# A change to a kernel

A Trainium2 kernel in raw Bass. Each change is traced through the code before it is run; then its result is given, and at the end why.

## The inputs

From the reference program:

~~~python
kernel_name = 'mk_flamingo_gated_d4_seqx_r8_c0e18e'
~~~

The reference program's inputs, by name, type and shape:

~~~text
x: float32 [16, 128, 128]
ctx_1024: float32 [16, 77, 128]
fside_SxS2_0: float32 [128, 77]
g_xattn: float32 [4]
g_ffn: float32 [4]
L0_xattn_W1: float32 [8, 8]
L0_xattn_W2: float32 [128, 128]
L0_ffn_Wqkv: float32 [6, 128, 3072]
L0_ffn_q_scale: float32 [6, 64]
L0_ffn_k_scale: float32 [6, 64]
L0_ffn_Wo: float32 [6, 1024, 128]
L0_ffn_ln_g: float32 [6, 128]
L0_ffn_ln_b: float32 [6, 128]
L0_ffn_W1: float32 [6, 128, 682]
L0_ffn_b1: float32 [6, 682]
L0_ffn_W2: float32 [6, 341, 128]
L0_ffn_b2: float32 [6, 128]
L1_xattn_ln_scale: float32 [128]
L1_xattn_ln_bias: float32 [128]
L1_xattn_Wq: float32 [128, 512]
L1_xattn_Wkv: float32 [128, 1024]
L1_xattn_Wo: float32 [512, 128]
L1_ffn_gate_w: float32 [8, 128]
L1_ffn_gate_up_proj: float32 [8, 128, 256]
L1_ffn_down_proj: float32 [8, 128, 128]
L2_xattn_Wqkv: float32 [384, 128]
L2_xattn_bqkv: float32 [384]
L2_xattn_Wo: float32 [128, 128]
L2_xattn_bo: float32 [128]
L2_ffn_Wg_s: float32 [256, 128]
L2_ffn_Wu_s: float32 [256, 128]
L2_ffn_Wd_s: float32 [128, 256]
L2_ffn_Wg: float32 [8, 256, 128]
L2_ffn_Wu: float32 [8, 256, 128]
L2_ffn_Wd: float32 [8, 128, 256]
L2_ffn_Wr: float32 [8, 128]
L2_ffn_rb: float32 [8]
L3_xattn_Wq: float32 [128, 512]
L3_xattn_Wkv: float32 [128, 1024]
L3_xattn_null_kv: float32 [2, 64]
L3_xattn_ln_q_g: float32 [512]
L3_xattn_ln_q_b: float32 [512]
L3_xattn_ln_out_g: float32 [512]
L3_xattn_ln_out_b: float32 [512]
L3_xattn_Wout: float32 [512, 128]
L3_ffn_Wr: float32 [128, 8]
L3_ffn_br: float32 [8]
L3_ffn_W1: float32 [8, 128, 512]
L3_ffn_b1: float32 [8, 512]
L3_ffn_W2: float32 [8, 512, 128]
L3_ffn_b2: float32 [8, 128]
~~~

## The kernel

This version passes the check below. Parts that the changes do not touch are left out, as marked.

~~~python
from contextlib import ExitStack
import numpy as np
import concourse.bass as bass
from concourse import mybir
F32 = mybir.dt.float32
BF16 = mybir.dt.bfloat16
U32 = mybir.dt.uint32
ALU = mybir.AluOpType
ACT = mybir.ActivationFunctionType
AX = mybir.AxisListType
B, S, D, M = 16, 128, 128, 77
G = 2
IT = B // G
DEPTH, LH, LD = 6, 16, 64
QK_SCALE = 8.0
INNER = LH * LD
HID = int(D * 4 * 2 / 3)
# ... lines 18 to 21 left out
E1, E2, E3 = 8, 9, 8
EH2 = 256
FF3 = 512
# ... lines 25 to 27 left out
def constants():
# ... lines 29 to 39 left out
    scale = (base[None] ** power[:, None]).astype(np.float32)
    two = lambda a: np.concatenate([a, a], 1)
    cos, sin, scale = two(np.cos(f)), two(np.sin(f)), two(scale)
# ... lines 43 to 60 left out
def program(nc, dram, out):
    ctx = ExitStack()
    with ctx:
        def sb(name, shape, dt=F32):
            return ctx.enter_context(nc.sbuf_tensor(name, list(shape), dt))
        def sem(name):
            return ctx.enter_context(nc.semaphore(name))
        def pair(name, shape, dt=F32):
            return [sb(f"{name}{s}", shape, dt) for s in range(G)]
        X = sb("X", [S, B, D])
        Y = sb("Y", [S, B, D])
        ident, shift = sb("ident", [S, S]), sb("shift", [S, S])
# ... lines 73 to 81 left out
        gates = sb("gates", [S, 2, 4])
        eps_col, neghalf = sb("eps_col", [S, 1]), sb("neghalf", [S, 2 * LH])
# ... lines 84 to 91 left out
        LW = 3 * INNER + INNER + 2 * HID + 3 * D + D
        lw = [sb(f"lw{p}", [D, LW]) for p in range(2)]
# ... lines 94 to 119 left out
        moe3_r, moe3_rb = small[:, 1056:1064], small[:, 1064:1072]
        bo2, bvb = sb("bo2", [S, D]), sb("bvb", [D, S])
        xw = pair("xw", [S, D])
# ... lines 123 to 126 left out
        area = pair("area", [128, 5 * 2 * INNER + LH * (LD + 1) + 12 * 128])
        K2 = 2 * INNER
        def part(s, at, n, p=128):
            return area[s][0:p, at:at + n]
        bufs = range(G)
# ... lines 132 to 134 left out
        QKT = [part(s, 4 * K2, K2) for s in bufs]
# ... lines 136 to 159 left out
        acc = [part(s, 1024, D) for s in bufs]
        quad_at = [(q % G, 4096 + 2048 * (q // G)) for q in range(B // 4)]
        XQ, XNQ, XNTQ = ([part(s, at + 512 * k, 512) for s, at in quad_at] for k in range(3))
# ... lines 163 to 165 left out
        XNT = part(0, 2048, B * D).rearrange("p (b d) -> p b d", d=D)
        LG, PR, LEFT, RW = (part(1, 2048 + 128 * k, B * 8).rearrange("p (b e) -> p b e", e=8) for k in range(4))
        BEST, PLACE = (part(1, 2560 + 16 * k, B) for k in range(2))
        Q3 = [part(s, 0, 512) for s in bufs]
        Q3T = [part(s, 512, 512).rearrange("p (c n) -> p c n", n=S) for s in bufs]
        K3 = [part(s, 1024, 4 * KEYS3).rearrange("p (c n) -> p c n", n=KEYS3) for s in bufs]
        C3 = [part(s, 1336, 4 * 65).rearrange("p (c e) -> p c e", e=65) for s in bufs]
        K3T = [part(s, 1600, 512, KEYS3) for s in bufs]
        V3 = [part(s, 2112, 8 * 65, KEYS3).rearrange("p (h e) -> p h e", e=65) for s in bufs]
        O3 = [part(s, 2632, 512) for s in bufs]
        O3T = [part(s, 3144, 512).rearrange("p (c n) -> p c n", n=S) for s in bufs]
        K3E = [part(s, 3656, 4 * KEYS3).rearrange("p (c n) -> p c n", n=KEYS3) for s in bufs]
# ... lines 178 to 189 stand in the diff
        o_st, o_mv, o_ve, o_rs, o_gain = (pair(n, [S, k]) for n, k in (("o_st", 6), ("o_mv", 2), ("o_ve", 1), ("o_rs", 1), ("o_gain", 1)))
        w_st, w_mv = sb("w_st", [D, 6]), sb("w_mv", [D, 2])
# ... lines 192 to 204 stand in the diff
        lw_loaded = [sem("lw_loaded0"), sem("lw_loaded1")]
        late_loaded = sem("late_loaded")
        ctx_loaded = [sem("ctx_loaded0"), sem("ctx_loaded1")]
        expert_loaded = [sem(f"expert_loaded{j}") for j in range(4)]
        stored = sem("stored")
        consts_cast, tables_ready, gates_ready = sem("consts_cast"), sem("tables_ready"), sem("gates_ready")
        table_link, late_prep = sem("table_link"), sem("late_prep")
        v_ones = sem("v_ones")
        x_updated, ffn_done, ffn_gated = sem("x_updated"), sem("ffn_done"), sem("ffn_gated")
        xw_ready, ln_stats, ln_mean, ln_var, ln_rstd = (sem(n) for n in ("xw_ready", "ln_stats", "ln_mean", "ln_var", "ln_rstd"))
        x_normed, xnT_ps, xnT_ready = sem("x_normed"), sem("xnT_ps"), sem("xnT_ready")
        ln2_stats, ln2_mean, ln2_var, ln2_rstd, x_normed2 = (sem(n) for n in ("ln2_stats", "ln2_mean", "ln2_var", "ln2_rstd", "x_normed2"))
        k_ps, v_ps, q_ps, kT_ready, v_ready, kx_ready, qT_ready = (sem(n) for n in ("k_ps", "v_ps", "q_ps", "kT_ready", "v_ready", "kx_ready", "qT_ready"))
# ... lines 218 to 220 left out
        strip_pT, xb_ready, vb_ps = sem("strip_pT"), sem("xb_ready"), sem("vb_ps")
        l_y, l_xsT_ps, l_xsT, l_qk_ps, l_sq, l_ss, l_ssf, l_ln, l_rn, l_qkn, l_rb, l_rsum, l_vm = (
            sem("l_" + n) for n in ("y", "xsT_ps", "xsT", "qk_ps", "sq", "ss", "ssf", "ln", "rn", "qkn", "rb", "rsum", "vm"))
        l_qkT_ps, l_qkT, l_v_ps, l_v, l_sc_ps, l_max, l_shift, l_exp, l_pT_ps, l_pT, l_pv_ps, l_rc, l_o = (
            sem("l_" + n) for n in ("qkT_ps", "qkT", "v_ps", "v", "sc_ps", "max", "shift", "exp", "pT_ps", "pT", "pv_ps", "rc", "o"))
        l_oT_ps, l_oT, l_att_ps, l_y1, l_yb, l_sh_ps, l_st, l_mv, l_ve, l_rs, l_xn, l_xnT_ps, l_xnT = (
            sem("l_" + n) for n in ("oT_ps", "oT", "att_ps", "y1", "yb", "sh_ps", "st", "mv", "ve", "rs", "xn", "xnT_ps", "xnT"))
        l_gate_ps, l_gelu, l_hid, l_ff_ps = (sem("l_" + n) for n in ("gate_ps", "gelu", "hid", "ff_ps"))
        m_link, m_gu_ps, m_silu, m_act, m_dn_ps, m_acc = (
            sem("m_" + n) for n in ("link", "gu_ps", "silu", "act", "dn_ps", "acc"))
# ... lines 231 to 237 stand in the diff
            sem("t_" + n) for n in ("v", "k", "klink", "kshift", "kexp", "kT_ps", "kT", "c_ps", "c"))
        t_qvar, t_qrs, t_qg, t_qshift, t_qexp, t_qT_ps, t_qT, t_o_ps, t_olink, t_ovar, t_ors, t_oT_ps, t_oT, t_y_ps = (
            sem("t_" + n) for n in ("qvar", "qrs", "qg", "qshift", "qexp", "qT_ps", "qT", "o_ps", "olink", "ovar", "ors", "oT_ps", "oT", "y_ps"))
        LN0, LNY, LN1, LN1F, LN2, LN2F, LN3, LN3F = (16 * i for i in range(8))
        NB = {LN0: 0, LN1: 16, LN2: 32, LN3: 48}
        NX = {LN1: 0, LN3: 16}
        def nth(base, it, s, per=1, k=0):
            return base * per + (it * G + s) * per + k + 1
# ... lines 246 to 260 left out
        QUADS = B // 4
# ... lines 262 to 265 left out
        CHOOSE = 14
        MOE = [
            dict(ln=LN1F, n=0, groups=[[0, 1], [2, 3], [4, 5], [6, 7]], experts=E1, shared=0, gu=gu1, down=lambda e: [moe1_d[:, e, :]],
                 r=moe1_r[:, :], prob=ACT.Exp, links=CHOOSE + 14, before=2, link0=0, group0=0, expert0=0, gate=gates[:, 1, 1:2]),
            dict(ln=LN2F, n=1, groups=[[e] for e in range(E2)], experts=E2, shared=1, gu=gu2,
                 down=lambda e: [moe2_d[:, e, c, :] for c in range(2)], r=moe2_r, prob=ACT.Sigmoid, links=CHOOSE + 2, before=1,
                 link0=CHOOSE + 14, group0=B * 4, expert0=B * E1, gate=gates[:, 1, 2:3]),
        ]
        GROUPS, EXPERTS = B * (4 + E2), B * (E1 + E2)
        def in_pairs(engine, halves):
# ... lines 276 to 279 left out
            halves((1, IT - 1), (0, IT - 1))
            halves(None, (1, IT - 1))
        def in_threes(engine, stages, behind_first=None):
            stages((0, 0), None, None)
            if behind_first:
                behind_first()
            stages((1, 0), (0, 0), None)
            with engine.Fori(0, IT - 1) as it:
                stages((0, it + 1), (1, it), (0, it))
# ... lines 289 to 308 stand in the diff
                self.l = lp * 2 + p
                self.it = lp * (2 * IT) + p * IT + pr
        def local_transformer(engine, halves, prepare=None, done=None):
            def layer(p, lp, last, last_pair=False):
                with engine.Fori(0, IT - 1) as pr:
# ... lines 314 to 332 left out
        def _(sp):
            def load(dst, name, done):
                sp.dma_start(dst, dram[name]).then_inc(done, 16)
            def context(a, s, b):
                sp.dma_start(ctxT[s][:, :], dram["ctxT"][:, b, :]).then_inc(ctx_loaded[s], 16)
# ... lines 338 to 361 left out
            def contexts(a):
                with sp.Fori(0, IT - 1) as it:
                    for s in range(G):
                        sp.wait_ge(v_ps, nth(16 * a, it, s))
                        context(a, s, it * G + s + G)
            behind = [(dst[:, :], dram[name], w1_loaded) for dst, name in (
# ... lines 368 to 378 left out
            def middle_values(s, w):
                sp.wait_ge(l_v, nth(0, w.it, s, 2, 1))
                for odd in range(2):
                    at = 64 * odd
                    sp.dma_start(LVM[s][at:at + 32, :, :], LV[s][at:at + 32, 1, :, :]).then_inc(l_vm, 16)
                    sp.dma_start(LVM[s][at + 32:at + 64, :, :], LV[s][at + 32:at + 64, 0, :, :]).then_inc(l_vm, 16)
            def halves(a, b):
                if a: middle_values(*a)
# ... lines 387 to 393 left out
            for dst, name in ((moe2_g, "moe2_g"), (moe2_u, "moe2_u"), (w2, "w2"), (w3, "w3"), (w3o, "w3o")):
                load(dst, name, late_loaded)
            load(moe2_d, "moe2_d", late_loaded)
            load(side[:, :], "side", late_loaded)
            for dst, name in ((og, "og"), (ob, "ob"), (bqkv, "bqkv"), (nullk, "nullk"), (moe2_r, "moe2_r"), (moe3_r, "moe3_r")):
                load(dst, name, late_loaded)
            for dst, name in ((qg, "qg"), (qb, "qb"), (moe2_rb, "moe2_rb"), (moe3_rb, "moe3_rb"), (bo2[:, :], "bo2")):
                sp.dma_start(dst, dram[name].partition_broadcast(128)).then_inc(late_loaded, 16)
            contexts(2)
            first_contexts(3)
# ... lines 404 to 433 stand in the diff
                pe.wait_ge(ready, n)
                nc.tensor.transpose(ps[s][:, 0, 0:S], xn[s][:, :], ident[:, :]).then_inc(xnT_ps, 1)
            def attention(a, i):
                H, dv, C, HB, OB = a["H"], a["dv"], a["C"], a["HB"], a["OB"]
                no = NB[a["ln"]]
                def keys(s, it):
                    pe.wait_ge(ctx_loaded[s], 16 * (IT * i + it + 1))
                    pe.wait_ge(x_updated, nth(a["ln"], it, s))
                    for c in range(C):
                        last = nc.tensor.matmul(ps[s][:, 2, c * M:(c + 1) * M], a["wk"][:, c * 128:(c + 1) * 128],
                                                ctxT[s][:, :], start=True, stop=True)
                    last.then_inc(k_ps, 1)
                def values(s, it):
                    nc.tensor.matmul(ps[s][0:M, 3, 0:H * dv], ctxT[s][:, :], a["wv"], start=True, stop=True).then_inc(v_ps, 1)
# ... lines 448 to 510 left out
            def strip_attention(a, i):
                no, ln = NB[a["ln"]], a["ln"]
                def keys(s, it):
                    pe.wait_ge(ctx_loaded[s], 16 * (IT * i + it + 1))
                    nc.tensor.matmul(ps_kt, a["wk"], ctxT[s][:, :], start=True, stop=True).then_inc(k_ps, 1)
                def values(s, it):
                    pe.wait_ge(x_updated, nth(ln, it, s))
                    nc.tensor.matmul(ps_v, ctxT[s][:, :], a["wv"], start=True, stop=True).then_inc(v_ps, 1)
# ... lines 519 to 556 left out
                def stages(a, b, c):
# ... lines 558 to 572 left out
            def tokens_T(s, w):
                pe.wait_ge(l_y, nth(0, w.it, s))
                nc.tensor.transpose(ps[s][:, 0, 0:S], xw[s][:, :], ident[:, :]).then_inc(l_xsT_ps, 1)
# ... lines 576 to 587 left out
            def values(s, w, j):
                pe.wait_ge(l_qkT, nth(0, w.it, s, 4, keys_first(2 + j)))
                heads = wqkv[w.p][:, K2:K2 + INNER].rearrange("p (c k e) -> p c k e", k=2, e=LD)
                for odd in range(2):
                    last = nc.tensor.matmul(ps[s][64 * odd:64 * odd + 64, 2 + j, :].rearrange("p (c e) -> p c e", e=LD),
                                            xsT[s][:, 64 * j:64 * j + 64], heads[:, :, odd, :], start=True, stop=True)
                last.then_inc(l_v_ps, 1)
            def near_keys(s, c, odd, n):
                keys = QKT[s][64 * odd:64 * odd + 64, INNER + c * S:INNER + (c + 1) * S]
# ... lines 597 to 623 left out
            def probs_values(s, w, m):
# ... lines 625 to 629 left out
                for c in range(4):
                    for n in range(4):
                        for odd in range(2):
                            rows, out_rows = slice(64 * odd, 64 * odd + 64), slice(32 * n, 32 * n + 32)
                            at = (4 * m + c) * S + 32 * n
# ... lines 635 to 659 left out
            def up(s, w, value):
                if not value:
                    pe.wait_ge(l_xnT, nth(0, w.it, s))
                for c, (lo, hi) in enumerate(HC):
                    at = lo if value else HID + lo
# ... lines 665 to 667 left out
            def down(s, w):
                for c, (lo, hi) in enumerate(HC):
                    pe.wait_ge(l_hid, nth(0, w.it, s, 3, c))
                    last = nc.tensor.matmul(ps[s][:, 0, 128:256], hidT[s][0:hi - lo, c, :], wff2[w.p][0:hi - lo, c, :],
                                            start=(c == 0), stop=(c == 2))
                last.then_inc(l_ff_ps, 1)
# ... lines 674 to 705 left out
            def quad_T(n, q):
                pe.wait_ge(r_norm, n * QUADS + q + 1)
                for c in range(4):
                    last = nc.tensor.transpose(ps[q % G][:, 2 * (q // G), c * S:(c + 1) * S], XNQ[q][:, c * D:(c + 1) * D], ident[:, :])
                last.then_inc(r_T_ps, 1)
            def mixture(m):
# ... lines 712 to 733 left out
                def down(s, it, g):
# ... lines 735 to 744 left out
                    last.then_inc(m_dn_ps, 1)
                def halves(a, b):
                    for g in range(NG):
                        if b: down(*b, g)
                        if b and g + 2 < NG: gates_ups(*b, g + 2)
# ... lines 750 to 757 stand in the diff
                def values(s, it):
                    follow(pe, t_v, nth(0, it, s) - 1)
                    nc.tensor.matmul(ps3_v, ctxT[s][:, :], w3[:, 2, :], start=True, stop=True).then_inc(v_ps, 1)
                def normed_T(s, it):
                    pe.wait_ge(t_k, G + nth(0, it, s))
                    pe.wait_ge(x_normed, nth(NB[LN3], it, s))
                    nc.tensor.transpose(ps3_xnT, xn[s][:, :], ident[:, :]).then_inc(xnT_ps, 1)
                def queries(s, it):
                    follow(pe, t_qg, nth(0, it, s) - 1)
# ... lines 767 to 799 left out
                def outputs_T(s, it):
                    pe.wait_ge(o_ready, nth(48, it, s))
                    for c in range(4):
                        last = nc.tensor.transpose(ps3_T[:, c * S:(c + 1) * S], O3[s][:, c * 128:(c + 1) * 128], ident[:, :])
                    last.then_inc(t_oT_ps, 1)
                def project(s, it, products_held):
                    pe.wait_ge(t_c, products_held)
                    pe.wait_ge(t_oT, nth(0, it, s))
# ... lines 808 to 863 stand in the diff
            local_transformer(pe, halves)
            pe.wait_ge(ffn_gated, 1)
            pe.wait_ge(w1_loaded, 160)
            attention(XA[1], 1)
            mixture(MOE[0])
            pe.wait_ge(late_loaded, 288)
            pe.wait_ge(late_prep, 3)
            nc.tensor.matmul(ps_y, bvb[:, :], w2[:, 3, :], start=True, stop=True).then_inc(vb_ps, 1)
# ... lines 872 to 878 stand in the diff
                return nc.scalar.activation(dst, src, ACT.Identity if kw else ACT.Copy, **kw)
            def attention(a, i):
                H, dv, C, HB, no = a["H"], a["dv"], a["C"], a["HB"], NB[a["ln"]]
                def keys(s, it):
                    act.wait_ge(k_ps, nth(16 * i, it, s))
                    copy(XKT[s][:, 0:C * M], ps[s][:, 2, 0:C * M]).then_inc(kT_ready, 1)
                def values(s, it):
                    act.wait_ge(v_ps, nth(16 * i, it, s))
                    copy(heads4(XV[s][:, 0:H * (dv + 1)], dv + 1)[:, :, 0:dv],
                         ps[s][0:M, 3, 0:H * dv].rearrange("p (h e) -> p h e", e=dv)).then_inc(v_ready, 1)
# ... lines 889 to 920 left out
            def strip_attention(a, i):
                no = NB[a["ln"]]
                def keys(s, it):
                    act.wait_ge(k_ps, nth(16 * i, it, s))
                    kw = dict(bias=bqkv[:, 1:2]) if i == 2 else {}
                    copy(XKT[s][:, 0:M], ps_kt, **kw).then_inc(kT_ready, 1)
                def values(s, it):
                    act.wait_ge(v_ps, nth(16 * i, it, s))
                    copy(XVS[s].rearrange("p (g k x) -> p g k x", g=4, k=4)[:, :, :, 0:8],
                         ps_v.rearrange("p (g k e) -> p g k e", g=4, k=4)).then_inc(v_ready, 1)
# ... lines 931 to 944 left out
                def stages(a, b, c):
# ... lines 946 to 970 left out
            def values(s, w, j):
                act.wait_ge(l_v_ps, nth(0, w.it, s, 2, j))
                copy(LV[s][:, j, :, 0:LD], ps[s][:, 2 + j, :].rearrange("p (c e) -> p c e", e=LD)).then_inc(l_v, 1)
# ... lines 974 to 995 left out
            def gelu(s, w):
                act.wait_ge(l_gate_ps, nth(0, w.it, s, 2, 0))
                for c, (lo, hi) in enumerate(HC):
                    nc.scalar.activation(geluT[s][0:hi - lo, c, :], ps[s][0:hi - lo, 1, c * S:(c + 1) * S], ACT.Gelu,
                                         bias=lcol[w.p][0:hi - lo, 5 + c:6 + c]).then_inc(l_gelu, 1)
# ... lines 1001 to 1031 left out
            def quads_T(n):
                for q in range(QUADS):
                    act.wait_ge(r_T_ps, n * QUADS + q + 1)
                    copy(XNTQ[q], ps[q % G][:, 2 * (q // G), :]).then_inc(r_T, 1)
# ... lines 1036 to 1043 left out
                def halves(a, b):
                    for g in range(NG):
                        if b and g + 2 < NG: silu(*b, g + 2)
                        if a and g + 2 >= NG: silu(*a, g + 2 - NG)
                in_pairs(act, halves)
            def linear_attention():
# ... lines 1050 to 1052 left out
                def keys(s, it):
                    act.wait_ge(k_ps, nth(48, it, s))
                    copy(K3[s][:, :, 0:M], ps3_k).then_inc(t_k, 1)
                def values(s, it):
                    act.wait_ge(v_ps, nth(48, it, s))
                    copy(V3[s][0:M, :, 0:64], ps3_v.rearrange("p (h e) -> p h e", e=64)).then_inc(t_v, 1)
# ... lines 1059 to 1071 left out
                def query_exponentials(s, it):
                    act.wait_ge(t_qshift, nth(0, it, s))
                    nc.scalar.activation(Q3[s], Q3[s], ACT.Exp).then_inc(t_qexp, 1)
                def queries_T(s, it):
                    act.wait_ge(t_qT_ps, nth(0, it, s))
                    copy(Q3T[s].rearrange("p c n -> p (c n)"), ps3_T).then_inc(t_qT, 1)
# ... lines 1078 to 1106 stand in the diff
            strip_attention(XA[0], 0)
            act.wait_ge(v_ones, 4)
            local_transformer(act, halves)
            act.wait_ge(w1_loaded, 160)
            act.wait_ge(v_ones, 6)
            attention(XA[1], 1)
            mixture(MOE[0])
            act.wait_ge(late_prep, 2)
            act.wait_ge(v_ones, 8)
# ... lines 1116 to 1122 stand in the diff
                for q in range(QUADS):
                    pool.wait_ge(r_mean, n * QUADS + q + 1)
                    pool.tensor_tensor(VEQ[q], MVQ[q][:, :, 1], eps_col[:, 0:1].to_broadcast([S, 4]), ALU.add).then_inc(r_var, 1)
                    pool.wait_ge(r_var, n * QUADS + q + 1)
                    pool.tensor_tensor(RSQ[q], VEQ[q], neghalf[:, 0:4], ALU.pow).then_inc(r_rstd, 1)
            def inverse_std(base, s, it):
                pool.wait_ge(ln_mean, nth(NB[base], it, s))
                pool.tensor_tensor(ve[s][:, :], mv[s][:, 1:2], eps_col[:, :], ALU.add).then_inc(ln_var, 1)
# ... lines 1131 to 1147 left out
                def halves(a, b):
                    if a:
                        inverse_std(ln, *a)
                        second_inverse_std(*a)
                        spread_keys(*a)
                in_pairs(pool, halves)
            def strip_attention(a, i):
# ... lines 1155 to 1167 left out
                def stages(a, b, c):
# ... lines 1169 to 1199 left out
            def token_std(s, w):
                pool.wait_ge(l_mv, nth(0, w.it, s))
                pool.tensor_tensor(ve[s][:, :], mv[s][:, 1:2], eps_col[:, :], ALU.add).then_inc(l_ve, 1)
                pool.wait_ge(l_ve, nth(0, w.it, s))
                pool.tensor_tensor(rs[s][:, :], ve[s][:, :], neghalf[:, 0:1], ALU.pow).then_inc(l_rs, 1)
# ... lines 1205 to 1218 left out
            def linear_attention():
# ... lines 1220 to 1234 left out
                def tokens_normed(s, it):
                    pool.wait_ge(x_normed, nth(NB[LN3], it, s))
# ... lines 1237 to 1247 left out
                def stages(a, b, c):
# ... lines 1249 to 1278 left out
            for s in range(G):
                pool.wait_ge(ffn_gated, 1)
                pool.memset(XV[s], 1.0).then_inc(v_ones, 1)
            attention(XA[1], 1)
            quad_inverse_stds(1)
            for s in range(G):
                pool.wait_ge(x_updated, G + LN2)
                pool.memset(XVS[s], 0.0).then_inc(v_ones, 1)
# ... lines 1287 to 1293 stand in the diff
            def quad_norms(n, normed_sequence, behind=None):
                def statistics(q):
                    V.tensor_scalar(XQ[q].rearrange("p (b d) -> p b d", d=D), X[:, q * 4:q * 4 + 4, :], 1.0, None, ALU.mult).then_inc(r_x, 1)
                    for c in range(4):
                        last = V.bn_stats(STQ[q][:, c * 6:(c + 1) * 6], X[:, q * 4 + c, :])
                    last.then_inc(r_stats, 1)
                def means(q):
                    dve.wait_ge(r_stats, n * QUADS + q + 1)
# ... lines 1302 to 1322 left out
            def normed_columns(q, c):
                return XNQ[q][:, c * D:(c + 1) * D]
            def keep_T(n, q):
                dve.wait_ge(r_T, n * QUADS + q + 1)
                V.tensor_scalar(XNT[:, q * 4:q * 4 + 4, :], XNTQ[q].rearrange("p (b d) -> p b d", d=S), 1.0, None, ALU.mult).then_inc(r_kept, 1)
# ... lines 1328 to 1340 left out
            def attention(a, i):
# ... lines 1342 to 1384 left out
                def residual(s, it):
                    dve.wait_ge(y_ps, nth(16 * i, it, s))
                    V.scalar_tensor_tensor(X[:, it * G + s, :], ps[s][:, 3, 0:D], a["gate"], xw[s][:, :],
                                           ALU.mult, ALU.add).then_inc(x_updated, 1)
# ... lines 1389 to 1415 left out
            def strip_attention(a, i):
# ... lines 1417 to 1442 left out
                def residual(s, it):
# ... lines 1444 to 1449 left out
                def stages(a, b, c):
# ... lines 1451 to 1567 left out
            def mixture(m):
# ... lines 1569 to 1571 left out
                def behind(q):
                    keep_T(m["n"], q)
                    dve.wait_ge(r_lg_ps, quads + q + 1)
                    V.tensor_scalar(LG[:, q * 4:q * 4 + 4, :], ps[q % G][:, 1 + 2 * (q // G), 0:32].rearrange("p (b e) -> p b e", e=8),
                                    1.0, None, ALU.mult).then_inc(r_kept, 1)
# ... lines 1577 to 1647 left out
                def residual(s, it):
                    dve.wait_ge(m_acc, m["expert0"] + nth(0, it, s, m["experts"], m["experts"] - 1))
                    V.scalar_tensor_tensor(X[:, it * G + s, :], acc[s], m["gate"], X[:, it * G + s, :], ALU.mult, ALU.add).then_inc(x_updated, 1)
                def halves(a, b):
                    if a: taken(*a)
                    if b:
                        for g in range(NG):
                            product(*b, g)
                            if g: weighted(*b, g - 1)
                        weighted(*b, NG - 1)
                        residual(*b)
                in_pairs(dve, halves)
            def linear_attention():
# ... lines 1661 to 1689 left out
                def output_stats(s, it):
                    dve.wait_ge(o_ready, nth(48, it, s))
                    V.bn_stats(o_st[s][:, :], O3[s]).then_inc(t_olink, 1)
                    dve.compute_val(nth(0, it, s, 2, 0))
                    dve.wait_ge(x_loaded, 16)
                    dve.wait_ge(t_olink, nth(0, it, s, 2, 0))
                    V.bn_aggr(o_mv[s][:, :], o_st[s][:, :]).then_inc(t_olink, 1)
                def residual(s, it):
                    dve.wait_ge(t_gain, nth(0, it, s))
# ... lines 1699 to 1718 stand in the diff
                    V.tensor_tensor(w3o, w3o, og[:, :, None].to_broadcast([128, 4, D]), ALU.mult).then_inc(t_prep, 1)
                    dve.wait_ge(t_prep_ps, 2)
                    V.tensor_tensor(w3o, w3o, ps[1][:, 2, None, 0:D].to_broadcast([128, 4, D]), ALU.subtract).then_inc(t_prep, 1)
                dve.wait_ge(v_ones, 12)
                V.bn_stats(w_st[:, :], w3[:, 0, :]).then_inc(t_prep_link, 1)
                dve.wait_ge(t_prep_link, 1)
# ... lines 1725 to 1757 stand in the diff
            dve.wait_ge(x_loaded, 16)
            dve.wait_ge(w0_loaded, 112)
            dve.wait_ge(gates_ready, 1)
            V.tensor_copy(ident_b[:, :], ident[:, :]).then_inc(consts_cast, 1)
# ... lines 1762 to 1764 left out
            dve.wait_ge(x_updated, G + LNY)
# ... lines 1766 to 1775 left out
            V.tensor_tensor(side[:, :], side[:, :], side[:, :], ALU.add).then_inc(late_prep, 1)
            V.tensor_scalar(bq_s, bqkv[:, 0:1], 8 ** -0.5, None, ALU.mult).then_inc(late_prep, 1)
            V.tensor_scalar(bvb[:, :], bqkv[:, 2:3].to_broadcast([D, S]), 1.0, None, ALU.mult).then_inc(late_prep, 1)
            dve.wait_ge(vb_ps, 1)
            V.tensor_tensor(bo2[:, :], ps_y, bo2[:, :], ALU.add).then_inc(late_prep, 1)
            dve.wait_ge(late_prep, 4)
            V.tensor_scalar(bo2[:, :], bo2[:, :], gates[:, 0, 2:3], None, ALU.mult).then_inc(late_prep, 1)
# ... lines 1783 to 1789 stand in the diff
    col = lambda v: v.reshape(-1, 1)
    row = lambda v: v.reshape(1, -1)
    d = dict(constants())
# ... lines 1793 to 1807 left out
    for i, (lo, hi) in enumerate(HC):
# ... lines 1809 to 1839 left out
def kernel(**inputs):
# ... lines 1841 to 1844 left out
    dram = {k: nc.dram_tensor(f"in_{k}", v.shape, mybir.dt.from_np(v.dtype), kind="ExternalInput").ap() for k, v in arrays.items()}
# ... lines 1846 to 1849 left out
~~~

## The check

Each version is built for the chip and then run in the instruction-level simulator with its race detector on. The run must end, and the outputs must be finite and agree with the reference within bounds. A version can fail by a data race, a semaphore race, a deadlock, NaN or inf, wrong values, a read of memory that it has not written, or a refusal by the build. The simulator fills memory that was never written with NaN and refuses most reads of bytes that still belong to an earlier tile.

## Change 1, to the kernel above

~~~diff
--- before.py
+++ after.py
@@ -178,12 +178,17 @@
         XB3 = [part(s, 3968, D) for s in bufs]
         SQ3 = [part(s, 4096, 512) for s in bufs]
         EW = 2 * FF3 + 4 + D
-        place = [(j % G, 3 * K2 + (j // G) * EW) for j in range(4)]
-        F1 = [part(s, at, FF3) for s, at in place]
-        F2 = [part(s, at + FF3, FF3).rearrange("p (c n) -> p c n", n=D) for s, at in place]
-        FB1 = [part(s, at + 2 * FF3, 4) for s, at in place]
-        FB2 = [part(s, at + 2 * FF3 + 4, D) for s, at in place]
-        F1T = [part(s, 3 * K2 + 2 * EW, FF3).rearrange("p (c n) -> p c n", n=S) for s in bufs]
+        homes = [area[b % G][:, 4608 + b // G * EW:4608 + (b // G + 1) * EW] if b < 12 else lw[0][:, (b - 12) * EW:(b - 11) * EW]
+                 for b in range(B)]
+        F1 = [t[:, 0:FF3] for t in homes]
+        F2 = [t[:, FF3:2 * FF3].rearrange("p (c n) -> p c n", n=D) for t in homes]
+        FB1 = [t[:, 2 * FF3:2 * FF3 + 4] for t in homes]
+        FB2 = [t[:, 2 * FF3 + 4:EW] for t in homes]
+        F1T = [part(s, 4608 + 6 * EW, FF3).rearrange("p (c n) -> p c n", n=S) for s in bufs]
+        XE3 = xw
+        XNT3 = lw[1][:, 0:B * D].rearrange("p (b d) -> p b d", d=D)
+        e_st, e_mv, e_ln, e_rs = (pair(n, [S, k]) for n, k in (("e_st", 6), ("e_mv", 2), ("e_ln", 1), ("e_rs", 1)))
+        e_lg, best8, first8 = pair("e_lg", [1, 8]), pair("best8", [1, 8]), pair("first8", [1, 8], U32)
         ssq, rnq = pair("ssq", [S, 2 * LH]), pair("rnq", [S, 2 * LH])
         mx, negmx = pair("mx", [S, 16]), pair("negmx", [S, 16])
         q_var, q_ve, q_rs = pair("q_var", [S, 1]), pair("q_ve", [S, 1]), pair("q_rs", [S, 1])
@@ -192,13 +197,14 @@
         mean512, gv3 = sb("mean512", [D, D]), sb("gv3", [S, D])
         rc = pair("rc", [S, 16])
         rw, col = pair("rw", [S, 8]), pair("col", [S, 4])
-        toksum, tokmean = (sb(n, [D, B]) for n in ("toksum", "tokmean"))
-        best8, chosen = sb("best8", [1, B, 8]), sb("chosen", [1, B, 8], U32)
+        toksum = pair("toksum", [D, 1])
+        chosen = sb("chosen", [1, B, 1], U32)
         ps = [ctx.enter_context(nc.psum_tensor(f"ps{s}", [128, 4, 512], F32)) for s in range(G)]
         ps3_k, ps3_xnT = ps[0][:, 0, 0:4 * M].rearrange("p (c n) -> p c n", n=M), ps[0][:, 0, 384:512]
         ps3_v, ps3_q, ps3_kT = ps[0][0:M, 1, :], ps[0][:, 2, :], ps[0][0:KEYS3, 3, :]
         ps3_c, ps3_y, ps3_T = ps[1][:, 0, 0:4 * 65].rearrange("p (c e) -> p c e", e=65), ps[1][:, 0, 384:512], ps[1][:, 1, :]
         ps3_o = ps[1][:, 2:4, 0:4 * 65].rearrange("p k (c e) -> p k c e", e=65)
+        ps3_lg = ps[1][0:1, 0, 264:272]
         ps_kt, ps_xnT, ps_q = ps[0][:, 0, 0:M], ps[0][:, 0, 128:256], ps[0][:, 0, 256:384]
         ps_v, ps_o, ps_sums, ps_y = (ps[0][0:p, 3, 128 * k:128 * k + 128] for k, p in enumerate((M, S, S, S)))
         x_loaded, w0_loaded, w1_loaded = sem("x_loaded"), sem("w0_loaded"), sem("w1_loaded")
@@ -231,7 +237,7 @@
         m_rw = sem("m_rw")
         r_x, r_stats, r_mean, r_var, r_rstd, r_norm, r_T_ps, r_T, r_lg_ps, r_kept = (
             sem("r_" + n) for n in ("x", "stats", "mean", "var", "rstd", "norm", "T_ps", "T", "lg_ps", "kept"))
-        e_sum, e_mean, e_best, e_chosen = (sem("e_" + n) for n in ("sum", "mean", "best", "chosen"))
+        e_logits, e_best, e_chosen = (sem("e_" + n) for n in ("logits", "best", "chosen"))
         t_prep, t_prep_ps, t_sq, t_qb, t_qmax, t_crecip, t_orecip, t_gain, t_prep_link = (
             sem("t_" + n) for n in ("prep", "prep_ps", "sq", "qb", "qmax", "crecip", "orecip", "gain", "prep_link"))
         t_v, t_k, t_klink, t_kshift, t_kexp, t_kT_ps, t_kT, t_c_ps, t_c = (
@@ -289,20 +295,28 @@
                 stages((1, it + 1), (0, it + 1), (1, it))
             stages(None, (1, IT - 1), (0, IT - 1))
             stages(None, None, (1, IT - 1))
+        def in_fives(engine, stages, behind_first, tail):
+            def at(n):
+                return (n % G, n // G) if 0 <= n < B else None
+            def early(n):
+                stages(*(at(n - k) for k in range(5)))
+            early(0)
+            behind_first()
+            for n in range(1, 4):
+                early(n)
+            with engine.Fori(0, IT - 3) as it:
+                stages((0, it + 2), (1, it + 1), (0, it + 1), (1, it), (0, it))
+                stages((1, it + 2), (0, it + 2), (1, it + 1), (0, it + 1), (1, it))
+            for n in (B, B + 1):
+                early(n)
+            tail(lambda n: early(B + n))
         def follow(engine, done, count):
             if not isinstance(count, int) or count > 0:
                 engine.wait_ge(done, count)
+        def nothing():
+            pass
         def keys_first(j):
             return (j + 2) % 4
-        def in_quads(engine, halves):
-            def quad(q, last):
-                for j in range(3):
-                    halves((j + 1, q), (j, q))
-                halves(None if last else (0, q + 1), (3, q))
-            halves((0, 0), None)
-            with engine.Fori(0, QUADS - 1) as q:
-                quad(q, False)
-            quad(QUADS - 1, True)
         class At:
             def __init__(self, p, lp, pr):
                 self.p, self.lp, self.pr = p, lp, pr
@@ -404,30 +418,31 @@
             sp.wait_ge(v_ones, 12)
             for s in range(G):
                 sp.dma_start(V3[s][M:KEYS3, :, 0:64], dram["nullv"].rearrange("p (h e) -> p h e", e=64)).then_inc(late_loaded, 16)
-            contexts(3)
-            def expert(j, q):
-                e = sp.value_load(chosen[0:1, q * 4 + j, 0:1], min_val=0, max_val=E3 - 1)
+            def expert(b):
+                sp.wait_ge(e_chosen, b + 1)
+                if b >= 4:
+                    sp.wait_ge(expert_loaded[b % 4], 64 * (b // 4))
+                e = sp.value_load(chosen[0:1, b, 0:1], min_val=0, max_val=E3 - 1)
                 for dst, src in (
-                    (F1[j], dram["moe3_w1"][bass.ds(e, 1), :, :].rearrange("a p n -> (a p) n")),
-                    (F2[j], dram["moe3_w2"][bass.ds(e, 1), :, :, :].rearrange("a p c n -> (a p) c n")),
-                    (FB1[j], dram["moe3_b1"][bass.ds(e, 1), :, :].rearrange("a p n -> (a p) n")),
-                    (FB2[j], dram["moe3_b2"][bass.ds(e, 1), :].partition_broadcast(S)),
+                    (F1[b], dram["moe3_w1"][bass.ds(e, 1), :, :].rearrange("a p n -> (a p) n")),
+                    (F2[b], dram["moe3_w2"][bass.ds(e, 1), :, :, :].rearrange("a p c n -> (a p) c n")),
+                    (FB1[b], dram["moe3_b1"][bass.ds(e, 1), :, :].rearrange("a p n -> (a p) n")),
+                    (FB2[b], dram["moe3_b2"][bass.ds(e, 1), :].partition_broadcast(S)),
                 ):
-                    sp.dma_start(dst, src).then_inc(expert_loaded[j], 16)
-            def store(q):
-                sp.wait_ge(x_updated, G + LN3F + 4 * (q + 1))
-                sp.dma_start(out[:, bass.ds(q * 4, 4), :], X[:, bass.ds(q * 4, 4), :]).then_inc(stored, 16)
-            sp.wait_ge(ffn_gated, 1)
-            sp.wait_ge(e_chosen, B)
-            for j in range(4):
-                expert(j, 0)
-            with sp.Fori(0, QUADS - 1) as q:
-                for j in range(4):
-                    sp.wait_ge(m_acc, EXPERTS + 4 * q + j + 1)
-                    expert(j, q + 1)
-                store(q)
-            store(QUADS - 1)
-            sp.wait_ge(stored, 16 * QUADS)
+                    sp.dma_start(dst, src).then_inc(expert_loaded[b % 4], 16)
+            for b in range(B + 2):
+                if b < B - G:
+                    sp.wait_ge(v_ps, 48 + b + 1)
+                    context(3, b % G, b + G)
+                if b >= 4:
+                    expert(b - 4)
+            expert(B - 2)
+            expert(B - 1)
+            stores = ((0, 4), (4, 8), (8, 12), (12, 15), (15, 16))
+            for lo, hi in stores:
+                sp.wait_ge(x_updated, G + LN3F + hi)
+                sp.dma_start(out[:, lo:hi, :], X[:, lo:hi, :]).then_inc(stored, 16)
+            sp.wait_ge(stored, 16 * len(stores))
         @block.tensor
         def _(pe):
             def transpose_x(s, ready, n):
@@ -750,8 +765,10 @@
                         if a and g + 2 >= NG: gates_ups(*a, g + 2 - NG)
                 in_pairs(pe, halves)
             def linear_attention():
-                def keys(s, it):
+                def keys(s, it, kept):
                     pe.wait_ge(ctx_loaded[s], 16 * (IT * 3 + it + 1))
+                    if kept is not None:
+                        pe.wait_ge(r_kept, kept)
                     for c in range(4):
                         last = nc.tensor.matmul(ps3_k[:, c, :], w3[:, 1, c * 128:(c + 1) * 128], ctxT[s][:, :], start=True, stop=True)
                     last.then_inc(k_ps, 1)
@@ -808,56 +825,62 @@
                     for c in range(4):
                         last = nc.tensor.matmul(ps3_y, O3T[s][:, c, :], w3o[:, c, :], start=(c == 0), stop=(c == 3))
                     last.then_inc(t_y_ps, 1)
-                def stages(a, b, c):
+                def tokens_T(s, it):
+                    pe.wait_ge(x_normed2, nth(16, it, s))
+                    nc.tensor.transpose(ps3_xnT, XE3[s][:, :], ident[:, :]).then_inc(r_T_ps, 1)
+                def logits(s, it):
+                    pe.wait_ge(r_kept, nth(4 * QUADS, it, s))
+                    nc.tensor.matmul(ps3_lg, toksum[s][:, :], moe3_r, start=True, stop=True).then_inc(r_lg_ps, 1)
+                def stages(a, b, c, d, e):
                     if b:
                         values(*b)
                         keys_T(*b)
-                    if a: keys(*a)
+                    if a: keys(*a, nth(4 * QUADS, *reversed(e)) if e else None)
                     if c: outputs_T(*c)
                     if b: keys_values(*b)
                     if a:
                         normed_T(*a)
                         queries(*a)
                     if b: queries_T(*b)
+                    if d: tokens_T(*d)
                     if c: project(*c, nth(0, *reversed(b or c)))
+                    if e: logits(*e)
                     if b: outputs(*b)
                 def gain_sums():
                     pe.wait_ge(t_prep, 3)
                     for c in range(4):
                         last = nc.tensor.matmul(ps[1][:, 2, 0:D], mean512[:, :], w3o[:, c, :], start=(c == 0), stop=(c == 3))
                     last.then_inc(t_prep_ps, 1)
+                def up(b):
+                    pe.wait_ge(expert_loaded[b % 4], 64 * (b // 4 + 1))
+                    if b >= G:
+                        pe.wait_ge(m_silu, GROUPS + b - 1)
+                    for c in range(4):
+                        last = nc.tensor.matmul(ps[b % G][:, 2, c * S:(c + 1) * S], F1[b][:, c * 128:(c + 1) * 128],
+                                                XNT3[:, b, :], start=True, stop=True)
+                    last.then_inc(m_gu_ps, 1)
+                def down(b):
+                    pe.wait_ge(m_silu, GROUPS + b + 1)
+                    pe.wait_ge(m_acc, EXPERTS + b - 1)
+                    for c in range(4):
+                        last = nc.tensor.matmul(ps[b % G][:, 3, 0:D], F1T[b % G][:, c, :], F2[b][:, c, :],
+                                                start=(c == 0), stop=(c == 3))
+                    last.then_inc(m_dn_ps, 1)
+                def tail(late):
+                    up(0)
+                    up(1)
+                    late(2)
+                    down(0)
+                    late(3)
+                    for b in range(2, B):
+                        up(b)
+                        down(b - 1)
+                    down(B - 1)
                 pe.wait_ge(x_updated, G + LN3)
                 for c in range(4):
                     last = nc.tensor.matmul(ps3_y, ob[:, c:c + 1].to_broadcast([D, S]), w3o[:, c, :], start=(c == 0), stop=(c == 3))
                 last.then_inc(t_prep_ps, 1)
-                in_threes(pe, stages, gain_sums)
-            def chosen_expert():
-                for q in range(QUADS):
-                    quad_T(2, q)
-                for q in range(QUADS):
-                    pe.wait_ge(e_mean, q + 1)
-                    for c in range(4):
-                        last = nc.tensor.matmul(ps[q % G][0:1, 1 + 2 * (q // G), c * 8:(c + 1) * 8], tokmean[:, q * 4 + c:q * 4 + c + 1], moe3_r,
-                                                start=True, stop=True)
-                    last.then_inc(r_lg_ps, 1)
-                pe.wait_ge(r_kept, 6 * QUADS)
-                def up(j, q):
-                    pe.wait_ge(expert_loaded[j], 64 * (q + 1))
-                    for c in range(4):
-                        last = nc.tensor.matmul(ps[j % G][:, 2, c * S:(c + 1) * S], F1[j][:, c * 128:(c + 1) * 128],
-                                                XNT[:, q * 4 + j, :], start=True, stop=True)
-                    last.then_inc(m_gu_ps, 1)
-                def down(j, q):
-                    pe.wait_ge(m_silu, GROUPS + q * 4 + j + 1)
-                    pe.wait_ge(m_acc, EXPERTS + q * 4 + j - 1)
-                    for c in range(4):
-                        last = nc.tensor.matmul(ps[j % G][:, 3, 0:D], F1T[j % G][:, c, :], F2[j][:, c, :],
-                                                start=(c == 0), stop=(c == 3))
-                    last.then_inc(m_dn_ps, 1)
-                def halves(a, b):
-                    if a: up(*a)
-                    if b: down(*b)
-                in_quads(pe, halves)
+                in_fives(pe, stages, gain_sums, tail)
             pe.wait_ge(w0_loaded, 112)
             strip_attention(XA[0], 0)
             pe.wait_ge(consts_cast, 2)
@@ -872,7 +895,6 @@
             strip_attention(XA[2], 2)
             mixture(MOE[1])
             linear_attention()
-            chosen_expert()
         @block.scalar
         def _(act):
             def copy(dst, src, **kw):
@@ -1078,29 +1100,46 @@
                 def outputs_T(s, it):
                     act.wait_ge(t_oT_ps, nth(0, it, s))
                     copy(O3T[s].rearrange("p c n -> p (c n)"), ps3_T).then_inc(t_oT, 1)
-                def stages(a, b, c):
+                def token_std(s, it):
+                    act.wait_ge(ln2_mean, nth(16, it, s))
+                    nc.scalar.activation(e_ln[s][:, :], e_mv[s][:, 1:2], ACT.Ln, bias=eps_col[:, :]).then_inc(ln2_var, 1)
+                    act.wait_ge(ln2_var, nth(16, it, s))
+                    nc.scalar.activation(e_rs[s][:, :], e_ln[s][:, :], ACT.Exp, scale=-0.5).then_inc(ln2_rstd, 1)
+                def tokens_T(s, it):
+                    b = it * G + s
+                    act.wait_ge(r_T_ps, nth(2 * QUADS, it, s))
+                    nc.scalar.activation(XNT3[:, b, :], ps3_xnT, ACT.Copy, accum_out=toksum[s][:, :]).then_inc(r_kept, 1)
+                def stages(a, b, c, d, e):
                     if b:
                         key_exponentials(*b)
                         keys_T(*b)
-                        values(*b)
+                    if d: token_std(*d)
+                    if b: values(*b)
                     if a: keys(*a)
                     if c: outputs_T(*c)
                     if a: normed_T(*a)
                     if b: query_exponentials(*b)
                     if a: query_squares(*a)
                     if b: queries_T(*b)
+                    if d: tokens_T(*d)
+                def hidden(b):
+                    act.wait_ge(expert_loaded[b % 4], 64 * (b // 4 + 1))
+                    act.wait_ge(m_gu_ps, GROUPS + b + 1)
+                    if b >= G:
+                        act.wait_ge(m_dn_ps, GROUPS + b - 1)
+                    for c in range(4):
+                        last = nc.scalar.activation(F1T[b % G][:, c, :], ps[b % G][:, 2, c * S:(c + 1) * S], ACT.Relu, bias=FB1[b][:, c:c + 1])
+                    last.then_inc(m_silu, 1)
+                def tail(late):
+                    hidden(0)
+                    hidden(1)
+                    late(2)
+                    late(3)
+                    for b in range(2, B):
+                        hidden(b)
                 act.wait_ge(v_ones, 12)
-                in_threes(act, stages)
-            def chosen_expert():
-                quads_T(2)
-                def hidden(j, q):
-                    act.wait_ge(m_gu_ps, GROUPS + q * 4 + j + 1)
-                    for c in range(4):
-                        last = nc.scalar.activation(F1T[j % G][:, c, :], ps[j % G][:, 2, c * S:(c + 1) * S], ACT.Relu, bias=FB1[j][:, c:c + 1])
-                    last.then_inc(m_silu, 1)
-                def halves(a, b):
-                    if a: hidden(*a)
-                in_quads(act, halves)
+                nc.scalar.preload_act_table_set("natural_log_exp_and_others")
+                in_fives(act, stages, nothing, tail)
             act.wait_ge(w0_loaded, 112)
             nc.scalar.activation(gates[:, :, :], gates[:, :, :], ACT.Tanh).then_inc(gates_ready, 1)
             act.wait_ge(v_ones, 2)
@@ -1116,7 +1155,6 @@
             strip_attention(XA[2], 2)
             mixture(MOE[1])
             linear_attention()
-            chosen_expert()
         @block.gpsimd
         def _(pool):
             def quad_inverse_stds(n):
@@ -1287,7 +1325,6 @@
             strip_attention(XA[2], 2)
             quad_inverse_stds(2)
             linear_attention()
-            quad_inverse_stds(3)
         @block.vector
         def _(dve):
             V = nc.vector
@@ -1699,20 +1736,64 @@
                     dve.wait_ge(xb_ready, nth(16, it, s))
                     dve.wait_ge(t_y_ps, nth(0, it, s))
                     V.scalar_tensor_tensor(X[:, it * G + s, :], ps3_y, o_gain[s][:, 0:1], XB3[s], ALU.mult, ALU.add).then_inc(x_updated, 1)
-                def stages(a, b, c):
+                def token_statistics(s, it):
+                    dve.compute_val(nth(0, it, s))
+                    dve.wait_ge(x_updated, G + nth(LN3, it, s))
+                    V.bn_stats(e_st[s][:, :], X[:, it * G + s, :]).then_inc(ln2_stats, 1)
+                def token_means(s, it):
+                    dve.compute_val(nth(0, it, s))
+                    dve.wait_ge(x_loaded, 16)
+                    dve.wait_ge(ln2_stats, nth(16, it, s))
+                    V.bn_aggr(e_mv[s][:, :], e_st[s][:, :]).then_inc(ln2_mean, 1)
+                def tokens_normed(s, it):
+                    dve.wait_ge(ln2_rstd, nth(16, it, s))
+                    V.tensor_scalar(XE3[s][:, :], X[:, it * G + s, :], e_mv[s][:, 0:1], e_rs[s][:, 0:1],
+                                    ALU.subtract, ALU.mult).then_inc(x_normed2, 1)
+                def logits(s, it):
+                    dve.wait_ge(r_lg_ps, nth(2 * QUADS, it, s))
+                    V.scalar_tensor_tensor(e_lg[s][:, :], ps3_lg, 1.0 / S, moe3_rb[0:1, :], ALU.mult, ALU.add).then_inc(e_logits, 1)
+                def best(s, it):
+                    dve.wait_ge(e_logits, nth(0, it, s))
+                    V.max(best8[s][:, :], e_lg[s][:, :]).then_inc(e_best, 1)
+                def choice(s, it):
+                    dve.wait_ge(e_best, nth(0, it, s, 2, 0))
+                    V.max_index(first8[s][:, :], best8[s][:, :], e_lg[s][:, :]).then_inc(e_best, 1)
+                def choice_kept(s, it):
+                    dve.wait_ge(e_best, nth(0, it, s, 2, 1))
+                    V.tensor_copy(chosen[0:1, it * G + s, :], first8[s][:, 0:1]).then_inc(e_chosen, 1)
+                def stages(a, b, c, d, e):
                     if a:
                         statistics(*a)
+                        if d: token_statistics(*d)
                         aggregated_x(LN3, *a)
+                    elif d: token_statistics(*d)
+                    if d: token_means(*d)
                     if b: query_maxima(*b)
                     if a: normalised(*a)
                     if c: output_stats(*c)
                     if b: key_sums_inverse(*b)
+                    if d: tokens_normed(*d)
                     if a: key_maxima(*a)
                     if b: products(*b)
+                    if e: logits(*e)
                     if c: residual(*c)
+                    if e: best(*e)
                     if b: query_sums_inverse(*b)
                     if a: query_gains(*a)
+                    if e: choice(*e)
                     if b: outputs(*b)
+                    if e: choice_kept(*e)
+                def expert(b):
+                    dve.wait_ge(expert_loaded[b % 4], 64 * (b // 4 + 1))
+                    dve.wait_ge(m_dn_ps, GROUPS + b + 1)
+                    V.tensor_tensor(acc[b % G], ps[b % G][:, 3, 0:D], FB2[b], ALU.add).then_inc(m_acc, 1)
+                    dve.wait_ge(m_acc, EXPERTS + b + 1)
+                    V.scalar_tensor_tensor(X[:, b, :], acc[b % G], gates[:, 1, 3:4], X[:, b, :], ALU.mult, ALU.add).then_inc(x_updated, 1)
+                def tail(late):
+                    late(2)
+                    late(3)
+                    for b in range(B):
+                        expert(b)
                 def output_weights():
                     dve.wait_ge(t_prep_ps, 1)
                     V.tensor_scalar(gv3[:, :], ps3_y, gates[:, 0, 3:4], None, ALU.mult).then_inc(t_prep, 1)
@@ -1725,33 +1806,7 @@
                 V.bn_aggr(w_mv[:, :], w_st[:, :]).then_inc(t_prep_link, 1)
                 dve.wait_ge(t_prep_link, 2)
                 V.tensor_scalar(w3[:, 0, :], w3[:, 0, :], w_mv[:, 0:1], None, ALU.subtract).then_inc(t_prep, 1)
-                in_threes(dve, stages, output_weights)
-            def chosen_expert():
-                def behind(q):
-                    keep_T(2, q)
-                    four = slice(q * 4, q * 4 + 4)
-                    V.tensor_reduce(toksum[:, four], XNTQ[q].rearrange("p (b d) -> p b d", d=S), AX.X, ALU.add).then_inc(e_sum, 1)
-                    dve.wait_ge(e_sum, q + 1)
-                    V.tensor_scalar(tokmean[:, four], toksum[:, four], 1.0 / S, None, ALU.mult).then_inc(e_mean, 1)
-                    dve.wait_ge(r_lg_ps, 2 * QUADS + q + 1)
-                    V.tensor_tensor(LG[0:1, four, :], ps[q % G][0:1, 1 + 2 * (q // G), 0:32].rearrange("p (b e) -> p b e", e=8),
-                                    moe3_rb[0:1, None, :].to_broadcast([1, 4, 8]), ALU.add).then_inc(r_kept, 1)
-                dve.wait_ge(x_updated, G + LN3F)
-                quad_norms(3, normed_columns, behind)
-                dve.wait_ge(r_kept, 6 * QUADS)
-                for n in range(B):
-                    V.max(best8[0:1, n, :], LG[0:1, n, :]).then_inc(e_best, 1)
-                dve.wait_ge(e_best, B)
-                for n in range(B):
-                    V.max_index(chosen[0:1, n, :], best8[0:1, n, :], LG[0:1, n, :]).then_inc(e_chosen, 1)
-                def residual(j, q):
-                    dve.wait_ge(m_dn_ps, GROUPS + q * 4 + j + 1)
-                    V.tensor_tensor(acc[j % G], ps[j % G][:, 3, 0:D], FB2[j], ALU.add).then_inc(m_acc, 1)
-                    dve.wait_ge(m_acc, EXPERTS + q * 4 + j + 1)
-                    V.scalar_tensor_tensor(X[:, q * 4 + j, :], acc[j % G], gates[:, 1, 3:4], X[:, q * 4 + j, :], ALU.mult, ALU.add).then_inc(x_updated, 1)
-                def halves(a, b):
-                    if b: residual(*b)
-                in_quads(dve, halves)
+                in_fives(dve, stages, output_weights, tail)
             V.memset(seed[:, :], 0.0).then_inc(x_updated, G)
             dve.wait_ge(x_updated, G)
             V.memset(seed[:, :], 0.0).then_inc(ffn_done, G)
@@ -1783,7 +1838,6 @@
             strip_attention(XA[2], 2)
             mixture(MOE[1])
             linear_attention()
-            chosen_expert()
 def inputs_of(a):
     c = np.ascontiguousarray
     f = {k: np.asarray(v) for k, v in a.items()}
~~~

### Trace

1. The diff, hunk by hunk.
 - Buffers: the four expert slots become 16 `homes` (12 in `area` from 4608, four in `lw[0]`); F1T moves to 4608 + 6·EW; XNT3 goes in `lw[1]`; XE3 = xw; new e_* statistics tiles, e_lg, best8, first8.
 - `toksum` becomes a pair, `chosen` becomes [1,B,1], and `ps3_lg` = ps[1] bank 0, columns 264:272.
 - Semaphores: e_sum and e_mean go, e_logits is added.
 - `in_quads` is replaced by `in_fives`, with `nothing` added.
 - SP: contexts(3) is merged with the expert loads, and there are five stores.
 - PE: keys gain a r_kept wait; tokens_T, logits, up, down and tail are added; chosen_expert is removed.
 - ACT: token_std, tokens_T, hidden, tail and a table preload are added.
 - Pool: quad_inverse_stds(3) is removed.
 - DVE: token statistics, choice, expert and tail are added.

2. Space in `homes`. EW = 1024 + 4 + 128 = 1156. Twelve homes put six in each area: 4608 + 6·1156 = 11544, plus 512 for F1T = 12056. An area holds 10240 + 16·65 + 1536 = 12816. `lw` has 3072 + 1024 + 682 + 384 + 128 = 5290 columns, against 4·1156 = 4624 in lw[0] and 2048 in lw[1]. SQ3 ends at 4608, where the first home starts. The extents close.

3. PSUM. `ps3_c` occupies columns 0:260 of ps[1] bank 0, `ps3_lg` 264:272 and `ps3_y` 384:512. All are TensorE outputs, and each of c, lg and y is a whole group closed by `stop` before the next on the in-order PE. Does a reader meet a PE write in that bank? The code has PE `project` wait on `t_c`; DVE reads of lg and y are ordered partly by lines left out. The new groups do not interleave an open accumulation.

4. Semaphore bases. r_T_ps, r_lg_ps and r_kept previously counted norms n = 0 and 1. That gives r_T_ps 8, r_lg_ps 8 and r_kept 2·(4+4) = 16 before linear attention, which fits the removed `dve.wait_ge(r_kept, 6 * QUADS)` = 24 after one more norm. `nth(2 * QUADS, ...)` and `nth(4 * QUADS, ...)` start at 9 and 17, so the bases agree. The ln2_* semaphores start at 16, one step for each of the 16 sequences of attention LN1; that is consistent with NX = {LN1: 0, LN3: 16}.

5. `in_fives` by hand. `at(n)` gives (n % 2, n // 2), and `early(n)` passes tokens n, n−1, n−2, n−3, n−4 as a to e.
 - Before the loop: early(0), then 1, 2, 3, so a covers tokens 0 to 3.
 - Loop, it = 0: first call a = (0,2) = token 4, b = (1,1) = 3, c = (0,1) = 2, d = (1,0) = 1, e = (0,0) = 0. Second call a = (1,2) = 5. The lag is correct.
 - it = 3: tokens 10 and 11.
 - After the loop: early(16) has a = None, b = 15, c = 14, d = 13, e = 12. For that to follow, the loop must end with a = 15, which is (1, it+2) = (1,7), so it = 5.

6. Does `engine.Fori(0, IT - 3)` reach it = 5? IT = 8, so the bound is 5. The end convention can be read from lines that pass. In `in_threes` the loop `Fori(0, IT - 1)` calls `stages((0, it + 1), ...)` and is followed by `stages(None, (1, IT - 1), (0, IT - 1))`; with an exclusive end it runs 0 to 6 and a reaches (1,7) = token 15, whereas an inclusive end would reach (0,8) = token 16, beyond X. SP's `contexts`, with `it * G + s + G`, also needs a last it of 6 to give b = 15. The removed `in_quads` runs `Fori(0, QUADS - 1)` and then `quad(QUADS - 1, True)`. The end is therefore exclusive, and the new loop runs it = 0 to 4. Its last calls carry a = 12 and a = 13.

7. The consequence: positions n = 14 and n = 15 are never issued on PE, ACT or DVE. State after the loop (last n = 13): a done for tokens 0..13, b for 0..12, c for 0..11, d for 0..10, e for 0..9. Next comes n = 16.

8. PE at n = 16 first calls values(15): `follow(pe, t_v, nth(0, it, s) - 1)` = wait t_v ≥ 15. ACT raises t_v once per `values`, for b = 0..12, which gives 13. ACT's next `values` is for token 15 and waits `v_ps` ≥ 48 + 16, which only PE can raise; PE has issued 48 + 13. The two cannot progress.

9. DVE at n = 16: a is None, so token_statistics(13) comes first and waits `x_updated` ≥ G + LN3 + 14. Residuals have run for c = 0..11, so the count is G + LN3 + 12, and the remaining residuals lie behind that wait in DVE's own order. DVE stops. ACT's key_exponentials(15) depends on left-out lines, yet even past it ACT stops at values(15).

10. SP: the unrolled loop waits `sp.wait_ge(v_ps, 48 + b + 1)` for b up to 13, so b = 13 needs 62, while v_ps stands at 61. SP stops there too, with no store issued. Pool's printed lines show no change to its stages(a, b, c), so it presumably covers all 16 tokens and waits on x_normed and similar counts for tokens 14 and 15, which never come.

11. Does something fail before the stall? The steps for tokens 0..13 run at their intended lags. The DVE chain max, max_index, copy is tied by e_logits and e_best waits, with `nth(0, it, s, 2, k)` counting two per token. SP reads `chosen` only after e_chosen ≥ b + 1. expert(b) for b ≥ 4 waits for the previous DMA set on its semaphore. XE3 = xw is last read by earlier residuals, and x_updated ≥ G + LN3 precedes its use. No earlier fault is evident in the printed lines.

12. Weighing. The skipped trips n = 14 and 15 are certain on every schedule and leave PE, ACT, DVE and SP on waits that no remaining instruction can meet. A race in the parts left out is possible but not shown. The forecast is that the kernel will stop making progress after token 13 has entered the pipeline, whether the build or the simulator reports it.

Verdict before the run: it deadlocks (chance of passing: 3 in 100).

### Result

The version deadlocked.

~~~text
DeadlockException: Deadlock detected!
simulate(): machine quiescent with 24 timeline(s) still parked — deadlock:
  core 0 I-10766: parked on SemWait { wait: SyncWait { sync_type: semaphore, id: 124, ant_name: Some("ln_mean"), wait_mode: sem_ge_reg, wait_value: None, wait_reg: Some("Pool_tmp_10763") }, receive_overhead_ns: 35 }
  core 0 I-14127: parked on SemWait { wait: SyncWait { sync_type: semaphore, id: 119, ant_name: Some("x_updated"), wait_mode: sem_ge_imm, wait_value: Some(112), wait_reg: None }, receive_overhead_ns: 7 }
  core 0 I-7129: parked on SemWait { wait: SyncWait { sync_type: semaphore, id: 231, ant_name: Some("t_v"), wait_mode: sem_ge_imm, wait_value: Some(15), wait_reg: None }, receive_overhead_ns: 29 }
  core 0 I-806: parked on SemWait { wait: SyncWait { sync_type: semaphore, id: 136, ant_name: Some("v_ps"), wait_mode: sem_ge_imm, wait_value: Some(62), wait_reg: None }, receive_overhead_ns: 0 }
  core 0 I-9389: parked on SemWait { wait: SyncWait { sync_type: semaphore, id: 234, ant_name: Some("t_kshift"), wait_mode: sem_ge_imm, wait_value: Some(16), wait_reg: None }, receive_overhead_ns: 8 }
[cut]
~~~

## Trying a fix

Steps 6 to 10 found this fault: `Fori(0, IT - 3)` skips tokens 14 and 15. The message's `t_v` 15 is step 8's wait, `x_updated` 112 = 2 + 96 + 14 is step 9's, and `v_ps` 62 = 48 + 14 is step 10's. The message is cut afterwards.

~~~diff
--- before.py
+++ after.py
@@ -305,5 +305,5 @@
             for n in range(1, 4):
                 early(n)
-            with engine.Fori(0, IT - 3) as it:
+            with engine.Fori(0, IT - 2) as it:
                 stages((0, it + 2), (1, it + 1), (0, it + 1), (1, it), (0, it))
                 stages((1, it + 2), (0, it + 2), (1, it + 1), (0, it + 1), (1, it))
~~~

With end `IT - 2` the loop runs `it` from 0 to 5, so `a` covers tokens 4 to 15, and `early(B)` then follows at the right lag on PE, ACT and DVE. No buffer or semaphore base changes. The expert tail now runs for the first time; a hidden race there, or a clash over `lw` and `area` with left-out users, is the remaining risk. A pass is likely. Chance of passing: 86 in 100.

The patched version failed with a data race.

~~~text
PsumBankConflict: PSUM bank conflict (core 0): PE WRITE(ps1) and the earlier DVE READ(ps1) both use PSUM bank 4, partitions 0-31, and nothing orders them: the earlier instruction is DVE instruction #4719 and engine PE is only synchronized with DVE instructions through #4718. Two engines may not access one 2048-byte PSUM bank within the same 32-partition quadrant at the same time, reads included and whether or not their bytes overlap (here partitions 0-0 on DVE and 0-0 on PE): the bank is one single-ported RAM per partition and the hardware does not arbitrate. On trn2 the NEFF runs to completion and NRT reports TRAINIUM_NC_ERROR_TYPE_PSUM_COLLISION (NRT_EXEC_COMPLETED_WITH_ERR, code 1004), a colliding read can return corrupted data and a colliding Activation or DVE write is mostly dropped; measured for every pairing of a PE write, an Activation read or write and a DVE read or write in one block, clean across quadrants and across banks. Order the two with a semaphore wait, or put them on different banks. (neuron-cc's scheduler fences such pairs, in a pass concourse does not run; Tile s
~~~

### A second try, on top of the first

The first fault is gone; this one was hidden behind it. Bank 4 is `ps[1]` bank 0, and a one-partition PE write there is `ps3_lg`. In `late(3)`, PE issues `logits` for token 15 after waiting `r_kept` 32. That orders it after ACT's `tokens_T(15)`, hence after DVE's `tokens_normed(15)`, likely #4718. In that same call DVE next reads `ps3_lg` for token 14, likely #4719. Earlier calls are covered by a later `x_normed2` wait, but at n = 19 `d` is None, so `tokens_T` supplies none. The change's `late(3)` in PE's `tail` set this off. PE needs DVE's fifteenth `e_logits` there; `tail` suffices because only token 15 lacks the order. The message is cut in its closing general remarks.

~~~diff
--- before.py
+++ after.py
@@ -872,4 +872,5 @@
                     late(2)
                     down(0)
+                    pe.wait_ge(e_logits, B - 1)
                     late(3)
                     for b in range(2, B):
~~~

DVE raises `e_logits` once per token, so 15 means that token 14's read has ended. DVE reaches it in its own `late(2)`, whose PE and ACT inputs are issued before the new wait, so no cycle forms. The sixteenth increment follows PE's last `logits`, so the count is safe. The expert tail has still not run; its printed waits agree, but left-out users of `lw` or `area` could conflict. Chance of passing: 88 in 100.

The patched version passed the check.

The run confirms that the two patches together pass the check; the patched version was not run on a chip. It cures both faults and keeps the change. The `e_logits` wait takes one overlap: PE's last `logits` now follows DVE's read of token 14.

One statement is false. "The expert tail has still not run" overlooks that PE issues `up(0)`, `up(1)` and `down(0)` before `late(3)`, where the first try failed.

## Why change 1 failed

A software pipeline may step from its loop to its epilogue only at the next token, because each wait needs increments that the program actually issues. That rule comes from the code. Before the change, `in_threes` and `in_quads` both went on where their loops ended. A chip would be harmed: the skill page on hangs names unsatisfiable semaphore waits as a cause.

The second fault has a rule of its own, from the skill page on PSUM: a TensorE write and a VectorE read may not meet in one bank and quadrant, whatever their bytes, and the hardware neither arbitrates nor stalls. A wait on a third engine's increment orders, of DVE's work, only what the waits behind that increment had covered, so `r_kept` says nothing of a DVE read issued after `tokens_normed`. The removed `chosen_expert` was safe because it wrote each quad's logits once, to `ps[q % G]` bank `1 + 2 * (q // G)`, and PE waited for `r_kept` at `6 * QUADS` before the experts.

The trace in hindsight. The forecast of a deadlock was right. Step 6 decided it by reading the exclusive end from `in_threes` and `contexts`.

One detail is false: step 9 says that past key_exponentials(15) ACT stops at values(15), but ACT's `stages` issues keys_T(15) before `values`, and that waits for a `t_kT_ps` which the parked PE cannot raise. ACT would be stuck either way. A timeline, likely ACT's, parks on `t_kshift`, before both. Step 10's guess about Pool is borne out by `ln_mean`.

Step 3 asked the right question, whether a reader meets a PE write in that bank, and left it open by leaning on left-out lines. The printed order of `stages` was enough to find the collision on `ps3_lg`: with no `project` and no `tokens_T` in the last call, nothing ties PE to DVE's read of token 14. Step 11's finding of no earlier fault agrees with the runs, as that collision comes after the point of the stall.

To carry over. When a software pipeline is deepened with a hand-written prologue, loop and epilogue, list the token of the last looped call and the first epilogue call and check that they are consecutive, reading the loop's end convention from a loop that already passes. Then walk the last epilogue calls, where stages fall away, and check that any two engines that touch one PSUM bank and quadrant are still ordered by a wait.
